# Reordering the Vector engine's schedule at the start of layer 1: residual mixing against the first block's score step

A Trainium2 kernel in raw Bass, reviewed for correctness before it was run.

## The reference

~~~python
import numpy as np
import jax
import jax.numpy as jnp
def _softmax(x, axis=-1):
    return jax.nn.softmax(x, axis=axis)
def _gelu(x):
    return jax.nn.gelu(x, approximate=True)
def _silu(x):
    return jax.nn.silu(x)
def _sigmoid(x):
    return jax.nn.sigmoid(x)
def _layernorm(x, axis=-1, eps=1e-05):
    m = jnp.mean(x, axis=axis, keepdims=True)
    v = jnp.var(x, axis=axis, keepdims=True)
    return (x - m) / jnp.sqrt(v + eps)
def _scatter_add(tgt, idx, src, axis=0):
    return tgt.at[idx].add(src)
def _segment_sum(src, seg, n):
    return jax.ops.segment_sum(src, seg, n)
kernel_name = 'mk_adaln_ffn_d2_seqx_r8_19e266'
def setup_inputs(seed: int=0):
    np.random.seed(seed)
    _w = jnp.asarray
    def _rec_inputs():
        import jax
        import jax.numpy as jnp
        _rk = jax.random.key(seed)
        x = 7.22e-05 + 1 * jax.random.normal(jax.random.fold_in(_rk, 1), (16, 128, 128), jnp.float32)
        _lenS = 128 - jax.random.randint(jax.random.fold_in(_rk, 7), (16,), 0, max(1, 128 // 4) + 1, jnp.int32)
        _lenS2 = 128 - jax.random.randint(jax.random.fold_in(_rk, 8), (16,), 0, max(1, 128 // 4) + 1, jnp.int32)
        fside_BxSxS_0 = 4.13588e-05 + 0.999923 * jax.random.normal(jax.random.fold_in(_rk, 11), (16, 128, 128), jnp.float32)
        itok_B_18_1004 = jax.random.randint(jax.random.fold_in(_rk, 12), (16,), 18, 1005, jnp.int32)
        itok_B_0_2 = jax.random.randint(jax.random.fold_in(_rk, 13), (16,), 0, 3, jnp.int32)
        return (x, fside_BxSxS_0, itok_B_18_1004, itok_B_0_2)
    x, fside_BxSxS_0, itok_B_18_1004, itok_B_0_2 = _rec_inputs()
    def _L0_cond_setup():
        import jax, jax.numpy as jnp
        import numpy as np
        B, L1, L2, DIN, DOUT, H = (8, 128, 128, 128, 128, 16)
        DH = DOUT // H
        SCALE = 1.0 / np.sqrt(DH).astype(np.float32)
        key = jax.random.key(seed)
        ks = jax.random.split(key, 13)
        s = 0.02
        return {'seq1': jax.random.normal(ks[0], (B, L1, DIN), jnp.float32), 'seq2': jax.random.normal(ks[1], (B, L2, DIN), jnp.float32), 'seq_len1': jax.random.randint(ks[2], (B,), 1, L1 + 1, jnp.int32), 'Wq': jax.random.normal(ks[3], (DIN, DOUT), jnp.float32) * s, 'bq': jnp.zeros((DOUT,), jnp.float32), 'Wk': jax.random.normal(ks[4], (DIN, DOUT), jnp.float32) * s, 'bk': jnp.zeros((DOUT,), jnp.float32), 'Wv': jax.random.normal(ks[5], (DIN, DOUT), jnp.float32) * s, 'bv': jnp.zeros((DOUT,), jnp.float32), 'Wo': jax.random.normal(ks[6], (DOUT, DOUT), jnp.float32) * s, 'bo': jnp.zeros((DOUT,), jnp.float32), 'b_prev': jax.random.normal(ks[7], (1, 1, DIN), jnp.float32) * s, 'b_self': jax.random.normal(ks[8], (1, 1, DIN), jnp.float32) * s}
    _L0_cond_all = _L0_cond_setup()
    _L0_cond_in = {k: v for k, v in _L0_cond_all.items() if k in ('Wq', 'bq', 'Wk', 'bk', 'Wv', 'bv', 'Wo', 'bo', 'b_prev', 'b_self')}
    del _L0_cond_all
    def _L0_ffn_setup():
        import jax, jax.numpy as jnp
        import numpy as np
        from jax import lax
        D_MODEL = 128
        D_FF = 512
        NUM_EXPERTS = 24
        TOP_K = 2
        key = jax.random.key(seed)
        ks = jax.random.split(key, 7)
        s1 = 1.0 / np.sqrt(D_MODEL)
        s2 = 1.0 / np.sqrt(D_FF)
        x = jax.random.normal(ks[0], (2, 128, D_MODEL), dtype=jnp.float32)
        gate_w = jax.random.uniform(ks[1], (D_MODEL, NUM_EXPERTS), jnp.float32, -s1, s1)
        gate_b = jax.random.uniform(ks[2], (NUM_EXPERTS,), jnp.float32, -s1, s1)
        w1 = jax.random.uniform(ks[3], (NUM_EXPERTS, D_MODEL, D_FF), jnp.float32, -s1, s1)
        b1 = jax.random.uniform(ks[4], (NUM_EXPERTS, D_FF), jnp.float32, -s1, s1)
        w2 = jax.random.uniform(ks[5], (NUM_EXPERTS, D_FF, D_MODEL), jnp.float32, -s2, s2)
        b2 = jax.random.uniform(ks[6], (NUM_EXPERTS, D_MODEL), jnp.float32, -s2, s2)
        return {'x': x, 'gate_w': gate_w, 'gate_b': gate_b, 'w1': w1, 'b1': b1, 'w2': w2, 'b2': b2}
    _L0_ffn_all = _L0_ffn_setup()
    _L0_ffn_in = {k: v for k, v in _L0_ffn_all.items() if k in ('gate_w', 'gate_b', 'w1', 'b1', 'w2', 'b2')}
    del _L0_ffn_all
    def _L1_cond_setup():
        import jax, jax.numpy as jnp
        import numpy as np
        NEG_INF = -1e+30
        key = jax.random.key(seed)
        k1, k2, k3, k4, k5 = jax.random.split(key, 5)
        B, S, D, A = (16, 128, 128, 32)
        hidden = jax.random.normal(k1, (B, S, D), dtype=jnp.float32)
        W1 = jax.random.normal(k2, (D, A), dtype=jnp.float32) / np.sqrt(D)
        b1 = jax.random.normal(k3, (A,), dtype=jnp.float32) * 0.01
        v = jax.random.normal(k4, (A,), dtype=jnp.float32) / np.sqrt(A)
        prompt_type_ids = jax.random.randint(k5, (B,), 0, 3, dtype=jnp.int32)
        return {'hidden': hidden, 'W1': W1, 'b1': b1, 'v': v, 'prompt_type_ids': prompt_type_ids}
    _L1_cond_all = _L1_cond_setup()
    _L1_cond_in = {k: v for k, v in _L1_cond_all.items() if k in ('W1', 'b1', 'v')}
    del _L1_cond_all
    def _L1_ffn_setup():
        import jax, jax.numpy as jnp
        import numpy as np
        B, S, D = (1, 256, 128)
        E, K, F = (8, 2, 176)
        NS = 2
        SCALE = 2.5
        def _swiglu_mlp(x, wg, wu, wd):
            return jax.nn.silu(x @ wg) * (x @ wu) @ wd
        key = jax.random.key(seed)
        ks = jax.random.split(key, 8)
        s = 0.02
        return {'hidden_states': jax.random.normal(ks[0], (B, S, D), jnp.float32), 'gate_w': jax.random.normal(ks[1], (E, D), jnp.float32) * s, 'w_gate': jax.random.normal(ks[2], (E, D, F), jnp.float32) * s, 'w_up': jax.random.normal(ks[3], (E, D, F), jnp.float32) * s, 'w_down': jax.random.normal(ks[4], (E, F, D), jnp.float32) * s, 'sw_gate': jax.random.normal(ks[5], (D, F * NS), jnp.float32) * s, 'sw_up': jax.random.normal(ks[6], (D, F * NS), jnp.float32) * s, 'sw_down': jax.random.normal(ks[7], (F * NS, D), jnp.float32) * s}
    _L1_ffn_all = _L1_ffn_setup()
    _L1_ffn_in = {k: v for k, v in _L1_ffn_all.items() if k in ('gate_w', 'w_gate', 'w_up', 'w_down', 'sw_gate', 'sw_up', 'sw_down')}
    del _L1_ffn_all
    return {'x': x, 'fside_BxSxS_0': fside_BxSxS_0, 'itok_B_18_1004': itok_B_18_1004, 'itok_B_0_2': itok_B_0_2, 'L0_cond_Wq': _L0_cond_in['Wq'], 'L0_cond_bq': _L0_cond_in['bq'], 'L0_cond_Wk': _L0_cond_in['Wk'], 'L0_cond_bk': _L0_cond_in['bk'], 'L0_cond_Wv': _L0_cond_in['Wv'], 'L0_cond_bv': _L0_cond_in['bv'], 'L0_cond_Wo': _L0_cond_in['Wo'], 'L0_cond_bo': _L0_cond_in['bo'], 'L0_cond_b_prev': _L0_cond_in['b_prev'], 'L0_cond_b_self': _L0_cond_in['b_self'], 'L0_ffn_gate_w': _L0_ffn_in['gate_w'], 'L0_ffn_gate_b': _L0_ffn_in['gate_b'], 'L0_ffn_w1': _L0_ffn_in['w1'], 'L0_ffn_b1': _L0_ffn_in['b1'], 'L0_ffn_w2': _L0_ffn_in['w2'], 'L0_ffn_b2': _L0_ffn_in['b2'], 'L1_cond_W1': _L1_cond_in['W1'], 'L1_cond_b1': _L1_cond_in['b1'], 'L1_cond_v': _L1_cond_in['v'], 'L1_ffn_gate_w': _L1_ffn_in['gate_w'], 'L1_ffn_w_gate': _L1_ffn_in['w_gate'], 'L1_ffn_w_up': _L1_ffn_in['w_up'], 'L1_ffn_w_down': _L1_ffn_in['w_down'], 'L1_ffn_sw_gate': _L1_ffn_in['sw_gate'], 'L1_ffn_sw_up': _L1_ffn_in['sw_up'], 'L1_ffn_sw_down': _L1_ffn_in['sw_down']}
def reference(x, fside_BxSxS_0, itok_B_18_1004, itok_B_0_2, L0_cond_Wq, L0_cond_bq, L0_cond_Wk, L0_cond_bk, L0_cond_Wv, L0_cond_bv, L0_cond_Wo, L0_cond_bo, L0_cond_b_prev, L0_cond_b_self, L0_ffn_gate_w, L0_ffn_gate_b, L0_ffn_w1, L0_ffn_b1, L0_ffn_w2, L0_ffn_b2, L1_cond_W1, L1_cond_b1, L1_cond_v, L1_ffn_gate_w, L1_ffn_w_gate, L1_ffn_w_up, L1_ffn_w_down, L1_ffn_sw_gate, L1_ffn_sw_up, L1_ffn_sw_down):
    import jax
    import jax.numpy as jnp
    def _L0_cond_ref(seq1, seq2, seq_len1, Wq, bq, Wk, bk, Wv, bv, Wo, bo, b_prev, b_self):
        import jax, jax.numpy as jnp
        import numpy as np
        B, L1, L2, DIN, DOUT, H = (8, 128, 128, 128, 128, 16)
        DH = DOUT // H
        SCALE = 1.0 / np.sqrt(DH).astype(np.float32)
        b, l1, _ = seq1.shape
        l2 = seq2.shape[1]
        query = seq2 + b_self
        key = jnp.concatenate([seq1 + b_prev, seq2 + b_self], 1)
        value = jnp.concatenate([seq1, seq2], 1)
        q = (query @ Wq + bq).reshape(b, l2, H, DH).transpose(0, 2, 1, 3)
        k = (key @ Wk + bk).reshape(b, l1 + l2, H, DH).transpose(0, 2, 1, 3)
        v = (value @ Wv + bv).reshape(b, l1 + l2, H, DH).transpose(0, 2, 1, 3)
        score_prev = jnp.einsum('bhqd,bhkd->bhqk', q, k[:, :, :l1]) * SCALE
        score_self = (q * k[:, :, l1:]).sum(-1, keepdims=True) * SCALE
        mask = jnp.arange(l1)[None, :] < seq_len1[:, None]
        score_prev = jnp.where(mask[:, None, None, :], score_prev, -jnp.inf)
        score = jnp.concatenate([score_prev, score_self], -1)
        weights = jax.nn.softmax(score, axis=-1)
        attn = jnp.einsum('bhqk,bhkd->bhqd', weights[..., :-1], v[:, :, :l1])
        attn = attn + weights[..., -1:] * v[:, :, l1:]
        attn = attn.transpose(0, 2, 1, 3).reshape(b, l2, H * DH)
        return attn @ Wo + bo
    def _L0_ffn_ref(x, gate_w, gate_b, w1, b1, w2, b2):
        import jax, jax.numpy as jnp
        import numpy as np
        from jax import lax
        D_MODEL = 128
        D_FF = 512
        NUM_EXPERTS = 24
        TOP_K = 2
        gate_scores = jnp.einsum('bsd,de->bse', x, gate_w) + gate_b
        topk_val, topk_idx = lax.top_k(gate_scores, TOP_K)
        sparse_gates = jax.nn.softmax(topk_val, axis=-1)
        combine = jnp.sum(jax.nn.one_hot(topk_idx, NUM_EXPERTS, dtype=x.dtype) * sparse_gates[..., None], axis=-2)
        h = jax.nn.gelu(jnp.einsum('bsd,edf->besf', x, w1) + b1[None, :, None, :], approximate=False)
        y = jnp.einsum('besf,efd->besd', h, w2) + b2[None, :, None, :]
        out = jnp.einsum('bse,besd->bsd', combine, y)
        return out + x
    def _L1_cond_ref(hidden, W1, b1, v, prompt_type_ids):
        import jax, jax.numpy as jnp
        import numpy as np
        NEG_INF = -1e+30
        B, S, D = hidden.shape
        attn_in = jnp.tanh(jnp.einsum('bsd,da->bsa', hidden, W1) + b1)
        scores = jnp.einsum('bsa,a->bs', attn_in, v)
        idx = jnp.arange(S)
        j = idx[:, None]
        l = idx[None, :]
        prefix_m = l <= j
        postfix_m = l >= j
        cloze_m = l != j
        pt = prompt_type_ids[:, None, None]
        mask = jnp.where(pt == 0, prefix_m[None], jnp.where(pt == 1, postfix_m[None], cloze_m[None]))
        masked_scores = jnp.where(mask, scores[:, None, :], NEG_INF)
        p = jax.nn.softmax(masked_scores, axis=-1)
        cnt = jnp.sum(mask, axis=-1).astype(hidden.dtype)
        pooled = jnp.einsum('bjl,bld->bjd', p, hidden) / cnt[..., None]
        return pooled
    def _L1_ffn_ref(hidden_states, gate_w, w_gate, w_up, w_down, sw_gate, sw_up, sw_down):
        import jax, jax.numpy as jnp
        import numpy as np
        B, S, D = (1, 256, 128)
        E, K, F = (8, 2, 176)
        NS = 2
        SCALE = 2.5
        def _swiglu_mlp(x, wg, wu, wd):
            return jax.nn.silu(x @ wg) * (x @ wu) @ wd
        identity = hidden_states
        x = hidden_states.reshape(-1, hidden_states.shape[-1])
        T = x.shape[0]
        logits = x.astype(jnp.float32) @ gate_w.astype(jnp.float32).T
        scores = jax.nn.softmax(logits, axis=-1)
        topk_w, topk_i = jax.lax.top_k(scores, K)
        topk_w = topk_w / (topk_w.sum(-1, keepdims=True) + 1e-20) * SCALE
        combine = jnp.zeros((T, E), jnp.float32).at[jnp.arange(T)[:, None], topk_i].set(topk_w)
        g = jax.nn.silu(jnp.einsum('td,edf->etf', x, w_gate)) * jnp.einsum('td,edf->etf', x, w_up)
        expert_out = jnp.einsum('etf,efd->etd', g, w_down)
        y = jnp.einsum('te,etd->td', combine, expert_out).astype(x.dtype)
        y = y.reshape(identity.shape)
        return y + _swiglu_mlp(identity, sw_gate, sw_up, sw_down)
    x = x + _L0_ffn_ref(_L0_cond_ref(x, fside_BxSxS_0, itok_B_18_1004, L0_cond_Wq, L0_cond_bq, L0_cond_Wk, L0_cond_bk, L0_cond_Wv, L0_cond_bv, L0_cond_Wo, L0_cond_bo, L0_cond_b_prev, L0_cond_b_self), L0_ffn_gate_w, L0_ffn_gate_b, L0_ffn_w1, L0_ffn_b1, L0_ffn_w2, L0_ffn_b2)
    x = x + _L1_ffn_ref(_L1_cond_ref(x, L1_cond_W1, L1_cond_b1, L1_cond_v, itok_B_0_2), L1_ffn_gate_w, L1_ffn_w_gate, L1_ffn_w_up, L1_ffn_w_down, L1_ffn_sw_gate, L1_ffn_sw_up, L1_ffn_sw_down)
    return x
_drawn_inputs = setup_inputs
def setup_inputs(seed=0):
    import zlib
    import numpy as np
    out = dict(_drawn_inputs(seed))
    spreads = {'L0_cond_bq': (0.0, 0.8),
     'L0_cond_bk': (0.0, 2.0),
     'L0_cond_bv': (0.0, 0.1),
     'L0_cond_bo': (0.0, 0.1)}
    factors = {'fside_BxSxS_0': 8.0,
     'L0_cond_Wq': 8.0,
     'L0_cond_Wk': 8.0,
     'L0_cond_Wv': 6.225,
     'L0_cond_b_prev': 8.0,
     'L0_cond_b_self': 8.0,
     'L0_ffn_gate_b': 3.371,
     'L0_ffn_w1': 4.445,
     'L0_ffn_b1': 5.646,
     'L0_ffn_w2': 3.397,
     'L0_ffn_b2': 8.826,
     'L1_cond_W1': 8.0,
     'L1_cond_b1': 200.0,
     'L1_cond_v': 8.0,
     'L1_ffn_gate_w': 8.0,
     'L1_ffn_w_gate': 8.0,
     'L1_ffn_w_up': 8.0,
     'L1_ffn_w_down': 8.0,
     'L1_ffn_sw_gate': 8.0,
     'L1_ffn_sw_up': 8.0,
     'L1_ffn_sw_down': 8.0}
    for name, (base, spread) in spreads.items():
        noise = np.random.default_rng([zlib.crc32(name.encode()), seed]).standard_normal(out[name].shape)
        drawn = base * np.exp(spread * noise) if base else spread * noise
        out[name] = jnp.asarray(drawn.astype(out[name].dtype))
    for name, factor in factors.items():
        out[name] = (out[name] * factor).astype(out[name].dtype)
    return out
~~~

## The kernel before

This version passed the check below.

Parts that the change does not touch are left out, as marked.

~~~python
from contextlib import ExitStack
import concourse.bass as bass
from concourse import mybir
ALU = mybir.AluOpType
ACT = mybir.ActivationFunctionType
AX_X = mybir.AxisListType.X
F32 = mybir.dt.float32
BF16 = mybir.dt.bfloat16
I32 = mybir.dt.int32
U32 = mybir.dt.uint32
P = 128
B = 16
H = 16
DH = P // H
NG, NJ = 4, 4
SCALE = float(DH) ** -0.5
BIG = 1.0e30
E0, F0 = 24, 512
C0 = F0 // P
RUNS = B + 1
REGION = RUNS * P
RING = 4
TABLE_TILE = 5
RUNS0 = 32
REGION0 = RUNS0 * P
EARLY = 12
DROP = float(2 ** 16)
EXTRA_MIN = B * 2 - E0
EXTRA_MAX = B * 2
EXTRA = EXTRA_MAX + 1
YROWS = B * P * 2 + 1
E1, F1 = 8, 176
FS = 2 * F1
FR = F1 - P
NSH = [(0, 128), (128, 128), (256, 96)]
NS1 = len(NSH)
RW = P + 2
# ... lines 38 to 41 left out
FILL_TILES = 14
FILLS = 10
XS_TILES = FILLS * FILL_TILES
YS1 = B * P * 2
A1 = 32
ROUTE_SCALE = 2.5
BLK = 4
NB = B // BLK
W = BLK * P
def attention_moe_kernel(nc, a, out, xs0_dram, ys_dram, xs1_dram, ys1_dram):
    ctx = ExitStack()
    with ctx:
        def sb(name, shape, dt=F32):
            return ctx.enter_context(nc.sbuf_tensor(name, shape, dt))
        def bank(name):
            return ctx.enter_context(nc.psum_tensor(name, [P, 512], F32))
        def sem(name):
            return ctx.enter_context(nc.semaphore(name))
# ... lines 60 to 376 left out
        VW = DH + 1
# ... lines 378 to 392 left out
        FIRST_CONSTS = 7
        CONSTS = 17
        ALL_CONSTS = CONSTS + 32
        KEYS_MASKED, HEADS_MASKED = 3, 6
        STEPS = B + 6
        LOADS = 6
# ... lines 399 to 1166 left out
        def _(dve):
# ... lines 1168 to 1427 left out
                v.engine_nop().then_inc(plan_ready, 1)
            def gates():
                dve.wait_ge(gap_exp, 1)
                ct.link(v.tensor_scalar(g1[:, :], eg[:, :], 1.0, None, ALU.add))
                ct.link(v.reciprocal(g1[:, :], g1[:, :]))
                ct.link(v.tensor_tensor(g2[:, :], g1[:, :], eg[:, :], ALU.mult))
            across = lambda t: t[:, :].unsqueeze(1).broadcast_to([P, BLK, P])
            along = lambda t, k: t[:, BLK * k:BLK * (k + 1)].unsqueeze(2).broadcast_to([P, BLK, P])
            cb = Chain(chain_b, 5 * NB + 1)
            def pool_bias(n):
                k, stage = n // 5, n % 5
                t, m = poolbias[:, BLK * k:BLK * (k + 1), :], term[:, BLK * k:BLK * (k + 1), :]
                cb.join()
                if stage == 0:
                    cb.add(v.tensor_tensor(t, across(prebias), along(is_pre, k), ALU.mult))
                if stage == 1:
                    cb.add(v.tensor_tensor(m, across(postbias), along(is_post, k), ALU.mult))
                if stage == 3:
                    cb.add(v.tensor_tensor(m, across(clozebias), along(is_cloze, k), ALU.mult))
                if stage in (2, 4):
                    cb.add(v.tensor_tensor(t, t, m, ALU.add))
            dve.wait_ge(biases_in, 16)
            dve.wait_ge(pool_const, ALL_CONSTS)
            words0 = []
            take_xT(0, 0, 0, True)
            for j in range(E0):
                take_xT(j + 1, (j + 1) % RING, (j + 1) // RING, True)
                if j % RING == 0:
                    words0.append(order_word(dve, j // RING))
                if j == TABLE_TILE:
                    read_table()
                if j == TABLE_TILE + 1:
                    gates()
                if j > 0:
                    take_y(j - 1, (j - 1) % RING, (j - 1) // RING, b2_ordered(j - 1))
                if j < 4:
                    plan(j)
                else:
                    pool_bias(j - 4)
            nr = dve.value_load(rounds[0:1, 0:1], min_val=EXTRA_MIN // RING, max_val=EXTRA_MAX // RING)
            first_extra = E0 // RING
            def extra_xT(n, r):
                take_xT(E0 + 1 + RING * n + r, (r + 1) % RING, n + first_extra + (r + 1) // RING, False)
            def keep_weights(word, r):
                e = of_round(word, r)
                v.tensor_copy(w2_r[r], w2_all[:, bass.ds(e, 1), :].rearrange("p o f -> p (o f)")).then_inc(weights_kept, 1)
                v.tensor_copy(b2_r[r], b2_all[:, bass.ds(e, 1), :].rearrange("p o d -> p (o d)")).then_inc(weights_kept, 1)
            def extra_y(n, r):
                j = RING * n + r
                dve.wait_ge(weights_kept, 2 * (j + 2))
                dve.wait_ge(y_out[r], 16 * (n + first_extra))
                dve.wait_ge(xT_ready, E0 + j + 1)
                carry(dve)
                v.tensor_copy(row_r[r][:, :], idx[:, E0 + j:E0 + j + 1] if isinstance(j, int) else idx[:, bass.ds(E0 + j, 1)])
                take_y(E0 + RING * n + r, r, n + first_extra, b2_r[r])
            dve.sem_inc(weights_kept, 2)
            extra_xT(0, 0)
            word = dve.value_load(round_words[0:1, 0:1], min_val=0, max_val=32 ** RING - 1)
            keep_weights(word, 0)
            take_y(E0 - 1, (E0 - 1) % RING, (E0 - 1) // RING, b2_ordered(E0 - 1))
            for r in range(1, RING):
                extra_xT(0, r)
                keep_weights(word, r)
                extra_y(0, r - 1)
            with dve.Fori(1, nr) as n:
                extra_xT(n, 0)
                word = round_word(dve, n)
                keep_weights(word, 0)
                extra_y(n - 1, RING - 1)
                for r in range(1, RING):
                    extra_xT(n, r)
                    keep_weights(word, r)
                    extra_y(n, r - 1)
            extra_y(nr - 1, RING - 1)
            cx = Chain(chain_x, 1000)
            def mixing(k):
                blk = slice(BLK * k, BLK * (k + 1))
                dve.wait_ge(y12_in[k % 2], 16 * (k // 2 + 1))
                dve.wait_ge(xa_ready, k + 1)
                for t in range(BLK):
                    b = BLK * k + t
                    cx.add(v.scalar_tensor_tensor(out=mix1[:, t, :], in0=y12[k % 2][:, t, 0, :], scalar=g1[:, b:b + 1], in1=xr[k % 2][:, t, :],
                                                  op0=ALU.mult, op1=ALU.add))
                cx.join()
                for t in range(BLK):
                    b = BLK * k + t
                    m = v.scalar_tensor_tensor(out=x2[:, b, :], in0=y12[k % 2][:, t, 1, :], scalar=g2[:, b:b + 1], in1=mix1[:, t, :],
                                               op0=ALU.mult, op1=ALU.add)
                m.then_inc(x2_ready, 1)
            def bend(k):
                dve.wait_ge(bend_in_ps, k + 1)
                if k >= 1:
                    dve.wait_ge(pool_exp, k)
                blk = slice(BLK * k, BLK * (k + 1))
                cx.link(v.tensor_tensor(ms[:, :, :], ps_chain[k % 2][:, :].rearrange("p (b l) -> p b l", b=BLK), poolbias[:, blk, :], ALU.add))
                v.tensor_reduce(nm[:, :], ms[:, :, :], AX_X, ALU.max, negate=True).then_inc(bend_ready, 1)
            def weigh(k):
                dve.wait_ge(pool_exp, k + 1)
                if k >= 1:
                    dve.wait_ge(pn_in_ps, k)
                blk = slice(BLK * k, BLK * (k + 1))
                cx.link(v.tensor_tensor(sc_[:, :], psum_[:, :], count[:, blk], ALU.mult))
                cx.link(v.reciprocal(rs_[:, :], sc_[:, :]))
                v.tensor_tensor(pn[:, :, :], pe_[:, :, :], rs_[:, :].unsqueeze(2).broadcast_to([P, BLK, P]), ALU.mult).then_inc(pn_ready, 1)
            def choose(k):
                dve.wait_ge(lg1_in_ps, k + 1)
                if k >= 1:
                    dve.wait_ge(e_done, k)
                    dve.wait_ge(rank1_in_ps, k)
                cx.link(v.tensor_copy(l8[:, :, :].rearrange("p b e -> p (b e)"), ps_chain[k % 2][:, 0:BLK * E1]))
                for t in range(BLK):
                    cx.add(v.max(top1[:, t, :], l8[:, t, :]))
                cx.join()
                for t in range(BLK):
                    cx.add(v.max_index(topi1[:, t, :], top1[:, t, :], l8[:, t, :]))
                v.tensor_tensor(ls10[:, :, E1:E1 + 2], top1[:, :, 0:2], top1[:, :, 0:1].broadcast_to([P, BLK, 2]), ALU.subtract)
                v.tensor_tensor(ls10[:, :, 0:E1], l8[:, :, :], top1[:, :, 0:1].broadcast_to([P, BLK, E1]), ALU.subtract).then_inc(ls_ready, 1)
                cx.join()
                cx.link(v.tensor_copy(topf1[:, :, :], topi1[:, :, 0:2]))
                for n in range(2):
                    cx.add(v.tensor_tensor(oh1[:, :, n, :], iota_e[:, 0:E1].unsqueeze(1).broadcast_to([P, BLK, E1]),
                                           topf1[:, :, n:n + 1].broadcast_to([P, BLK, E1]), ALU.is_equal))
                cx.join()
                v.tensor_tensor(pickb[:, :, :], oh1[:, :, 0, :], oh1[:, :, 1, :], ALU.add).then_inc(picks1_ready, 1)
            def find_places(k):
                r0, d = BLK * E1, ps_chain[k % 2]
                dve.wait_ge(rank1_in_ps, k + 1)
                cx.link(v.tensor_tensor(rank1[:, :, :], d[:, r0:2 * r0].rearrange("p (b e) -> p b e", b=BLK),
                                        held1[:, k, :].unsqueeze(1).broadcast_to([P, BLK, E1]), ALU.add))
                cx.add(v.tensor_tensor(held1[:, k + 1, :], d[:, 2 * r0:2 * r0 + E1], held1[:, k, :], ALU.add))
                for n in range(2):
                    cx.add(v.tensor_tensor(rsel1[:, :, n, :], oh1[:, :, n, :], rank1[:, :, :], ALU.mult))
                cx.join()
                cx.link(v.tensor_reduce(placef1[:, :], rsel1[:, :, :, :].rearrange("p b k e -> p (b k) e"), AX_X, ALU.add))
                v.tensor_copy(places1[:, BLK * k:BLK * (k + 1), :].rearrange("p b k -> p (b k)"), placef1[:, :]).then_inc(places_ready, 1)
            def route_gates(k):
                dve.wait_ge(e_done, k + 1)
                blk = slice(BLK * k, BLK * (k + 1))
                cx.add(v.tensor_reduce(z8[:, :], e10[:, :, 0:E1], AX_X, ALU.add))
                cx.add(v.tensor_tensor(s8[:, :], e10[:, :, E1:E1 + 1].rearrange("p b o -> p (b o)"), e10[:, :, E1 + 1:E1 + 2].rearrange("p b o -> p (b o)"), ALU.add))
                cx.add(v.tensor_scalar(gs1[:, :, :], e10[:, :, E1:E1 + 2], ROUTE_SCALE, None, ALU.mult))
                cx.join()
                cx.link(v.scalar_tensor_tensor(out=s8[:, :], in0=z8[:, :], scalar=1e-20, in1=s8[:, :], op0=ALU.mult, op1=ALU.add))
                cx.link(v.reciprocal(r8[:, :], s8[:, :]))
                for n in range(2):
                    m = v.tensor_tensor(rows[n][:, blk, P + 1:P + 2].rearrange("p b o -> p (b o)"), gs1[:, :, n:n + 1].rearrange("p b o -> p (b o)"),
                                        r8[:, :], ALU.mult)
                m.then_inc(gates1_ready, 1)
            def shared(k, c):
                n, m = NS1 * k + c, NSH[c][1]
                dve.wait_ge(silu_done, n + 1)
                if k > 0:
                    dve.wait_ge(out_acc, k)
                v.tensor_tensor(hsh[c][0:m, :], sg[n % 2][0:m, :], ps_up[n % 2][0:m, :], ALU.mult).then_inc(hsh_ready, 1)
            def shared_sum(k):
                blk = slice(BLK * k, BLK * (k + 1))
                dve.wait_ge(out_acc, k + 1)
                v.tensor_tensor(x2[:, blk, :], ps_rows[k % 2][:, :].rearrange("p (b d) -> p b d", b=BLK), x2[:, blk, :], ALU.add).then_inc(shared_in, 1)
            def order_tiles(part):
                levels, tiles = iota_k[:, 1:LEVELS1 + 1], ntf1[:, NB - 1, :]
                if part == 0:
                    cx.link(v.scalar_tensor_tensor(out=nti1[:, :, :], in0=held1[:, 1:, :], scalar=float(P - 1),
                                                   in1=region1[:, :].unsqueeze(1).broadcast_to([P, NB, E1]), op0=ALU.add, op1=ALU.subtract))
                    cx.link(v.tensor_scalar(nti1[:, :, :], nti1[:, :, :], 7, None, ALU.arith_shift_right))
                    cx.link(v.tensor_copy(ntf1[:, :, :], nti1[:, :, :]))
                    cx.link(v.tensor_tensor(under_level[:, :, :], levels.unsqueeze(2).broadcast_to([P, LEVELS1, E1]),
                                            tiles.unsqueeze(1).broadcast_to([P, LEVELS1, E1]), ALU.min))
                    cx.link(v.tensor_reduce(at_level[:, :], under_level[:, :, :], AX_X, ALU.add))
                    cx.add(v.tensor_scalar(past1[:, :], at_level[:, :], iota_p[:, 0:1], None, ALU.is_le))
                    cx.add(v.scalar_tensor_tensor(out=under1[:, :], in0=at_level[:, :], scalar=iota_p[:, 0:1], in1=at_level[:, :], op0=ALU.is_le, op1=ALU.mult))
                if part == 1:
                    cx.join()
                    cx.add(v.tensor_reduce(lev1[:, :], past1[:, :], AX_X, ALU.add))
                    cx.link(v.tensor_reduce(base1[:, :], under1[:, :], AX_X, ALU.max))
                    cx.add(v.scalar_tensor_tensor(out=turn1[:, :], in0=iota_p[:, 0:1], scalar=1.0, in1=base1[:, :], op0=ALU.add, op1=ALU.subtract))
                    cx.link(v.tensor_scalar(alive1[:, :], tiles, lev1[:, 0:1], None, ALU.is_gt))
                    cx.link(v.tensor_tensor_scan(prefix1[:, :], ones_e[:, 0:E1], alive1[:, :], 0.0, ALU.mult, ALU.add))
                    cx.link(v.scalar_tensor_tensor(out=sel1[:, :], in0=prefix1[:, :], scalar=turn1[:, 0:1], in1=alive1[:, :], op0=ALU.is_equal, op1=ALU.mult))
                    cx.link(v.tensor_tensor(sel1[:, :], sel1[:, :], iota_e[:, 0:E1], ALU.mult))
                    cx.link(v.tensor_reduce(table1[:, 0:1], sel1[:, :], AX_X, ALU.add))
                    v.scalar_tensor_tensor(out=table1[:, 1:2], in0=table1[:, 0:1], scalar=float(RUNS), in1=lev1[:, :], op0=ALU.mult, op1=ALU.add).then_inc(table1_ready, 1)
            def plan1():
                dve.wait_ge(table1_in_ps, 1)
                experts, places = ps_chain[0][0:1, 0:TILES1], ps_chain[0][0:1, P:P + 3 * WORDS1]
                cx.link(v.tensor_tensor(scaled1[:, :].rearrange("p (w t) -> p w t", t=3), places.rearrange("p (w t) -> p w t", t=3),
                                        pow256[:, :].unsqueeze(1).broadcast_to([1, WORDS1, 3]), ALU.mult))
                cx.link(v.tensor_reduce(wordp1[:, :], scaled1[:, :].rearrange("p (w t) -> p w t", t=3), AX_X, ALU.add))
                cx.add(v.tensor_copy(place1[:, :], wordp1[:, :]))
                cx.link(v.tensor_tensor(scaled1[:, 0:TILES1].rearrange("p (w t) -> p w t", t=8), experts.rearrange("p (w t) -> p w t", t=8),
                                        pow8[:, :].unsqueeze(1).broadcast_to([1, TILES1 // 8, 8]), ALU.mult))
                cx.link(v.tensor_reduce(wordf1[:, :], scaled1[:, 0:TILES1].rearrange("p (w t) -> p w t", t=8), AX_X, ALU.add))
                cx.link(v.tensor_copy(words1[:, :], wordf1[:, :]))
                v.engine_nop().then_inc(plan1_ready, 1)
            def bound_blocks():
                cx.link(v.tensor_reduce(most1[:, :], ntf1[:, 0:NB - 1, :], AX_X, ALU.max))
                cx.link(v.tensor_tensor(upto1[:, :, :], ntf1[:, NB - 1, :].unsqueeze(1).broadcast_to([P, NB - 1, E1]),
                                        most1[:, :].unsqueeze(2).broadcast_to([P, NB - 1, E1]), ALU.min))
                cx.link(v.tensor_reduce(bound1[:, :], upto1[:, :, :], AX_X, ALU.add))
                v.tensor_copy(bounds1[:, :], bound1[:, :]).then_inc(bounds1_ready, 1)
            mixing(0)
            cb.join()
            bend(0)
            for t in ht1:
                v.memset(t[:, F1:2 * P], 0.0).then_inc(ht1_zero, 1)
            dve.wait_ge(ht1_zero, 2)
            mixing(1)
            weigh(0)
            mixing(2)
            bend(1)
            choose(0)
            weigh(1)
            find_places(0)
            route_gates(0)
            mixing(3)
            shared(0, 0)
            shared(0, 1)
            choose(1)
            find_places(1)
            bend(2)
            route_gates(1)
            shared(0, 2)
            weigh(2)
            shared_sum(0)
            shared(1, 0)
            bend(3)
            shared(1, 1)
            choose(2)
            weigh(3)
            route_gates(2)
            find_places(2)
            shared(1, 2)
            shared_sum(1)
            choose(3)
            shared(2, 0)
            find_places(3)
            route_gates(3)
            shared(2, 1)
            order_tiles(0)
            shared(2, 2)
            order_tiles(1)
            shared(3, 0)
            plan1()
            shared_sum(2)
            shared(3, 1)
            shared(3, 2)
            shared_sum(3)
            def turned1(j):
                dve.wait_ge(xT1_in_ps, j + 1)
                if j >= 2:
                    dve.wait_ge(gu1_in_ps, j - 1)
                v.tensor_copy(xT1[j % 2][:, :], banks[j % 2][:, 0:P]).then_inc(xT1_ready, 1)
            def hidden1(j):
                dve.wait_ge(silu1_done, j + 1)
                if j >= 2:
                    dve.wait_ge(hT1_in_ps, j - 1)
                v.tensor_tensor(ht1[j % 2][:, 0:F1], sg1[j % 2][:, :], banks[2 + j % 2][:, F1:2 * F1], ALU.mult).then_inc(ht1_ready, 1)
            def result1(j):
                r = j % RING1
                dve.wait_ge(y1_in_ps, j + 1)
                if j >= RING1:
                    dve.wait_ge(y1_sent[r], 16 * (j // RING1))
                dve.wait_ge(xt1_in[r], 16 * (j // RING1 + 1))
                v.tensor_scalar(yb1[r][:, :], banks[6 + j % 2][:, 0:P], xt1[r][:, P + 1:P + 2], None, ALU.mult).then_inc(yb1_ready, 1)
            turned1(0)
            for j in range(TILES1 + 2):
                if j + 1 < TILES1:
                    turned1(j + 1)
                if j < TILES1:
                    hidden1(j)
                if j >= 2:
                    result1(j - 2)
                if j == RING1:
                    bound_blocks()
            for k in range(NB):
                blk = slice(BLK * k, BLK * (k + 1))
                dve.wait_ge(yy_in[k], 16)
                cx.link(v.tensor_tensor(yy[k][:, :, 0, :], yy[k][:, :, 0, :], yy[k][:, :, 1, :], ALU.add))
                dve.wait_ge(shared_in, NB)
                v.tensor_tensor(yy[k][:, :, 0, :], yy[k][:, :, 0, :], x2[:, blk, :], ALU.add).then_inc(ob_ready, 1)
_INS = ['x', 'xfT', 'first_w', 'ints', 'rest_w', 'second_w', 'wgu1', 'wsd', 'wdb1', 'L0_cond_Wo', 'L0_ffn_w1', 'L0_ffn_w2', 'L0_ffn_b2', 'L1_ffn_w_down']
def kernel(**inputs):
    import numpy as _np
    import concourse.bacc as _bacc
    from concourse import mybir as _mybir
    from concourse.bass_utils import run_bass_kernel_spmd as _run
    nc = _bacc.Bacc("TRN2", target_bir_lowering=False, num_devices=1)
    arrays, aps = {}, {}
    laid = {name: _np.asarray(v) for name, v in inputs.items()}
    f32 = _np.float32
    col = lambda name: laid[name].reshape(-1, 1)
    every = lambda name: _np.broadcast_to(laid[name].reshape(1, -1), (P, laid[name].size))
    grouped = lambda w: w.reshape(-1, NG, 2, 2, DH).transpose(0, 2, 1, 3, 4).reshape(-1, P)
    laid["xfT"] = _np.concatenate([laid["x"].transpose(0, 2, 1), laid["fside_BxSxS_0"].transpose(0, 2, 1)], axis=2)
    laid["ints"] = _np.concatenate([every("itok_B_18_1004"), every("itok_B_0_2")], axis=1)
    wo = grouped(laid["L0_cond_Wo"].T).T
    laid["first_w"] = _np.concatenate([laid["L0_cond_Wq"], laid["L0_cond_Wk"], grouped(laid["L0_cond_Wv"]), col("L0_cond_b_prev"),
                                       col("L0_cond_b_self"), col("L0_cond_bk"), col("L0_cond_bq")], axis=1)
    below = lambda rows, w: _np.concatenate([w, _np.zeros((rows - w.shape[0], w.shape[1]), f32)], axis=0)
    laid["rest_w"] = _np.concatenate([wo.T, _np.broadcast_to(col("L0_cond_bo"), (P, P)), laid["L0_ffn_gate_w"], every("L0_cond_bo"),
                                      every("L0_ffn_gate_b"), grouped(laid["L0_cond_bv"].reshape(1, P)).T, below(P, col("L1_cond_b1"))], axis=1)
    laid["second_w"] = _np.concatenate([laid["L1_cond_W1"], laid["L1_ffn_gate_w"].T, laid["L1_ffn_sw_gate"], laid["L1_ffn_sw_up"],
                                        below(P, _np.broadcast_to(col("L1_cond_v"), (A1, P)))], axis=1)
    laid["wgu1"] = _np.concatenate([laid["L1_ffn_w_gate"], laid["L1_ffn_w_up"]], axis=2).transpose(1, 0, 2).reshape(P, E1 * 2 * F1)
    laid["wsd"] = below(NS1 * P, laid["L1_ffn_sw_down"]).reshape(NS1, P, P).transpose(1, 0, 2).reshape(P, NS1 * P)
    laid["L0_cond_Wo"] = wo
    laid["wdb1"] = below(P, laid["L1_ffn_w_down"][:, P:F1].transpose(1, 0, 2).reshape(F1 - P, E1 * P))
    b1 = laid["L0_ffn_b1"].reshape(E0, C0, P).transpose(0, 2, 1)
    laid["L0_ffn_w1"] = _np.concatenate([laid["L0_ffn_w1"], b1], axis=2)
    laid["L0_ffn_w2"] = laid["L0_ffn_w2"].reshape(E0, C0, P, P).transpose(0, 2, 1, 3).reshape(E0, P, F0)
    for name in _INS:
        v = _np.ascontiguousarray(laid[name])
        arrays[f"in_{name}_dram"] = v
        aps[name] = nc.dram_tensor(f"in_{name}_dram", v.shape, _mybir.dt.from_np(v.dtype), kind="ExternalInput").ap()
    out = nc.dram_tensor("out_0_dram", (B, P, P), F32, kind="ExternalOutput").ap()
    xs0 = nc.dram_tensor("layer0_rows", (E0 * REGION0, RW), F32, kind="Internal").ap()
    ys = nc.dram_tensor("layer0_outputs", (YROWS, P), F32, kind="Internal").ap()
    xs1 = nc.dram_tensor("layer1_rows", (XS_TILES * P, RW), F32, kind="Internal").ap()
    ys1 = nc.dram_tensor("layer1_outputs", (YS1 + 1, P), F32, kind="Internal").ap()
    attention_moe_kernel(nc, aps, out, xs0, ys, xs1, ys1)
    r = _run(nc, [arrays], core_ids=[0])
    return r.results[0]["out_0_dram"]
~~~

## The change

The Vector program for layer 1 works block by block: `mixing` forms the layer-0 output, `bend` adds the pooling bias to the scores, and `weigh` normalises. `bend(0)` must wait for other engines to turn `x2` of block 0 into scores in PSUM. The change runs `mixing(1)` before that wait, so the Vector engine does useful work meanwhile and block 1 of `x2` is published earlier.

~~~diff
--- before.py
+++ after.py
@@ -1624,14 +1624,14 @@
                                         most1[:, :].unsqueeze(2).broadcast_to([P, NB - 1, E1]), ALU.min))
                 cx.link(v.tensor_reduce(bound1[:, :], upto1[:, :, :], AX_X, ALU.add))
                 v.tensor_copy(bounds1[:, :], bound1[:, :]).then_inc(bounds1_ready, 1)
             mixing(0)
+            mixing(1)
             cb.join()
             bend(0)
             for t in ht1:
                 v.memset(t[:, F1:2 * P], 0.0).then_inc(ht1_zero, 1)
             dve.wait_ge(ht1_zero, 2)
-            mixing(1)
             weigh(0)
             mixing(2)
             bend(1)
             choose(0)
~~~

## The check

The check is the build for the chip, then a run in the instruction-level simulator with its race detector on. The run must end, and the outputs must be finite and agree with the reference within bounds. The ways it can end:

A. it passes
B. a data race: two accesses to the same memory (SBUF, PSUM or DRAM) that nothing orders, a PSUM bank conflict among them
C. a semaphore race: a wait that different increments can meet, or an increment or clear that is not ordered with a wait and can change what the wait sees
D. deadlock or hang: instructions wait on each other for ever, whether the build finds the cycle, the simulator stops, or the run times out
E. NaN or inf turns up in an output or on the way
F. wrong values: finite, but they differ from the reference by more than the check allows
G. a read of memory that was never written or still holds another tile's data, or an access out of bounds
H. the build refuses the kernel: no space, an operand or instruction that the hardware rules do not allow, or a check of the builder such as low-precision accumulation
I. the chip stops the program with an error

## The review, before the run

The arithmetic is unchanged; only the Vector engine's order moves. `mixing(1)` now directly follows `mixing(0)`, ahead of `cb.join()`, `bend(0)` and the `ht1` memsets. The risks are the ordering that `bend(0)` used to supply, and waits that are now met earlier.

**`mix1`, the place that deserves the least trust.** It is one buffer for every block.
- The second stage of `mixing(0)` reads `mix1[:, t, :]` as `in1`. Only its last instruction signals, through `m.then_inc(x2_ready, 1)`, and nothing on the Vector engine waits for that directly.
- Before, `dve.wait_ge(bend_in_ps, k + 1)` and the `cx.link` in `bend(0)` stood between those reads and the next writes of `mix1`.
- Now the first stage of `mixing(1)` overwrites `mix1` behind only the `y12_in[1]` and `xa_ready` waits, which need not depend on block 0's second stage.
- The hazard is a write after a read on one in-order engine. Each slice is read four Vector instructions before it is overwritten: reads t=0..3, then writes t=0..3.
- The Trainium skill's VectorE page measures stale data for a read after a write on this engine. It describes no later write overtaking an earlier instruction's reads.
- The read-after-write inside each `mixing` keeps its `cx.join()`.
- A detector that demands completion of every earlier same-engine access would report a race here. One that credits in-order streaming would not. The visible code has no other bare case to settle it. The functions carry no same-engine reuse guard of their own, for example on `gs1` in `route_gates`.

**Chain counts.** `mixing(0)` adds 4 and joins. `mixing(1)` adds 4 more and joins on a target 4 higher. `bend(0)` then adds its link. All increments come from one engine in program order. `cb.join()` still precedes `bend(0)`, the first reader of the finished `poolbias`; `mixing` does not touch `poolbias` or `term`.

**Waits that could now deadlock.** `mixing(1)` needs `y12_in[1]` at 16 and `xa_ready` at 2.
- `y12` and `xr` each have two buffers, so block 1 uses slot 1 and need not wait for any consumer of block 0.
- A cycle would need the producer of `xa_ready` 2 or `y12_in[1]` to sit behind `bend_ready` 1. That producer is in the omitted lines.
- The old order ran `mixing(1)` before `weigh(0)`, hence before the wait on `pool_exp` 1. This suggests the producer does not follow the first exponential, but does not prove it.

**`x2_ready` reaches 2 earlier.** It can now do so before `bend(0)` has read its bank.
- `bend(0)` reads `ps_chain[0]` and block 1 uses `ps_chain[1]`, so early block-1 scores do not land on unread block-0 scores.
- Increments stay ordered, with one per block. A later refill gated on `x2_ready` of 1 or 2 still means what it did.
- `x2` is indexed by `b`, so blocks 0 and 1 write disjoint slices.

**`ms`, `nm`, `ht1`.** `bend(0)` is still the first user of `ms` and `nm`. Both `ht1` memsets and `dve.wait_ge(ht1_zero, 2)` still precede every `hidden1`.

**`mixing(2)` after `mixing(1)`.** `bend(0)`, the `ht1_zero` wait and the two links of `weigh(0)` lie between them. That pair is at least as well ordered as before.

**Shapes, initialisation, numerics.** Operands, dtypes and instruction forms are the same. `g1` and `g2` come from the linked `gates()` long before. No new read precedes its write, given the unchanged `y12_in` and `xa_ready` waits. The build sees the same instructions in another order.

The live doubts are the `mix1` overwrite and the hidden producer order. Neither is fully closed by a visible line. In-order execution on one engine makes the first benign on the machine, and the double buffering makes the second unlikely.

Chances: A 54%, B 33%, C 2%, D 7%, E 1%, F 1%, G 1%, H 0.5%, I 0.5%.

Forecast: A

## The result

The version failed with a data race.

~~~text
RaceCondition: Single-core race (core 0)
WRITE(qexp1) without proper synchronization with prior op READ(qexp1) which is DVE instruction #808, but this WRITE is only synchronized with DVE instructions through #807.
Prior Instruction I-10491 : DVE TensorScalarPtr wait:S[chain_x]>=4 out=[dt.float32@w2_all_set:[[12288, 128], [1, 128]]] in=[dt.float32@qexp0_set+128:[[2048, 128], [1, 128]], dt.float32@g2_set:[[16, 128], [1, 1]], dt.float32@qexp1_set:[[2048, 128], [1, 128]]] op0=AluOpType.mult reverse0=False op1=AluOpType.add reverse1=False apply_transpose=False is_tensor_scalar_addr=False is_scalar_tensor_tensor=True is_tensor_tensor_scan=False negate_second_output=False 
Current Instruction I-10497 : DVE TensorScalarPtr wait:S[xa_ready]>=2 out=[dt.float32@qexp1_set:[[2048, 128], [1, 128]]] in=[dt.float32@qexp0_set+1024:[[2048, 128], [1, 128]], dt.float32@g1_set+4:[[16, 128], [1, 1]], dt.float32@xr1_set:[[512, 128], [1, 128]]] op0=AluOpType.mult reverse0=False op1=AluOpType.add reverse1=False apply_transpose=False is_tensor_scalar_addr=False is_scalar_tensor_tensor=True is_tensor_tensor_scan=False negate_second_output=False  update:S[chain_x]++1
~~~

## The repair

A later version passed the same check. Against the failing version:

~~~diff
--- before.py
+++ after.py
@@ -1498,18 +1498,20 @@
                     extra_xT(n, r)
                     keep_weights(word, r)
                     extra_y(n, r - 1)
             extra_y(nr - 1, RING - 1)
             cx = Chain(chain_x, 1000)
             def mixing(k):
                 blk = slice(BLK * k, BLK * (k + 1))
                 dve.wait_ge(y12_in[k % 2], 16 * (k // 2 + 1))
                 dve.wait_ge(xa_ready, k + 1)
+                if k >= 1:
+                    dve.wait_ge(x2_ready, k)
                 for t in range(BLK):
                     b = BLK * k + t
                     cx.add(v.scalar_tensor_tensor(out=mix1[:, t, :], in0=y12[k % 2][:, t, 0, :], scalar=g1[:, b:b + 1], in1=xr[k % 2][:, t, :],
                                                   op0=ALU.mult, op1=ALU.add))
                 cx.join()
                 for t in range(BLK):
                     b = BLK * k + t
                     m = v.scalar_tensor_tensor(out=x2[:, b, :], in0=y12[k % 2][:, t, 1, :], scalar=g2[:, b:b + 1], in1=mix1[:, t, :],
                                                op0=ALU.mult, op1=ALU.add)
~~~

## Why

**The lines.** `mixing(k)` has two stages. The first writes `mix1[:, t, :]` for four values of t, then `cx.join()` runs. The second reads the same slices as `in1`. The second-stage instructions carry no chain increment; only the last one signals, through `m.then_inc(x2_ready, 1)`. `mix1` is one buffer for all blocks. The change makes `mixing(0)` and `mixing(1)` adjacent, so block 1 overwrites slices that block 0 has just read, with no wait for those reads.

**Matching the message.**
- The prior instruction, I-10491, waits for `S[chain_x]>=4`. `cx` is created just above `mixing`, and `mixing(0)` makes four `cx.add` calls before its join, so this is the second stage.
- Its output starts `w2_all_set`, its scalar starts `g2_set`, and its in0 is `qexp0_set+128`, which is slot 1 of row t = 0. It is therefore `mixing(0)` second stage, t = 0. In the message, `qexp1_set` holds `mix1`, `qexp0_set` holds `y12` and `w2_all_set` holds `x2`.
- The current instruction, I-10497, waits for `S[xa_ready]>=2`, takes scalar `g1_set+4` (b = 4), and reads `qexp0_set+1024`, which is 4 × 2 × 128 elements along. It is `mixing(1)` first stage, t = 0.
- Both name `qexp1_set` with no offset, so they touch `mix1[:, 0, :]`.

The last wait on Vector work before the overwrite is the join inside `mixing(0)`. It covers the four first-stage writes and none of the second-stage reads. This fits "only synchronized with DVE instructions through #807" when the read is #808. By the same message, neither `y12_in[1]` nor `xa_ready >= 2` carries any proof that #808 has finished.

**What ordered it before.** Between the two calls stood `cb.join()`, `bend(0)`, the two `ht1` memsets and `dve.wait_ge(ht1_zero, 2)`. The last of these can be followed on visible lines alone: the memsets follow block 0's reads on the same engine, increment `ht1_zero`, and are waited for before `mixing(1)`. `bend(0)` also waited for `bend_in_ps`, which presumably follows from `x2_ready`; its producer is left out. `Chain` is left out too, so exactly what a link orders is not shown.

**The repair.** `if k >= 1: dve.wait_ge(x2_ready, k)` precedes the first-stage writes. For k = 1 the wait is met only when the last second-stage instruction of `mixing(0)` has completed. The passing run shows that the checker takes this completion to cover the three earlier reads on the same engine as well. It is a real completion wait, so it cures the missing order and does not merely hide it. The shown difference leaves the new call order in place.

For k = 2 and k = 3 the same line looks redundant in this order. After `mixing(1)` come `bend(0)`, the `ht1_zero` wait and `weigh(0)`; after `mixing(2)` come `bend(1)`, `choose(0)` and more. No run with the wait at k = 1 only is shown.

**Not settled.** The message reports one conflict. The t = 1 to 3 slices have the same missing order, but no message names them.

## On a chip

Harm on a chip is not shown. The Trainium skill's VectorE page measures stale data without a semaphore for a read after a write on this engine, and says a next op that is not held starts before the pipeline has emptied. It reports nothing on a write after an earlier instruction's read, and here the writer comes four Vector instructions after the reader, so only the checker's objection is established.

## The review in hindsight

The review named the cause exactly, down to the buffer, the two stages and the missing wait, and gave B 33%, but it chose A.

The deciding step was "In-order execution on one engine makes the first benign on the machine". That is a claim about the chip, which the skill page does not settle. The check includes a race detector, and that an in-order queue would count for it as ordering was assumed, not shown.

The supporting remark was "The functions carry no same-engine reuse guard of their own, for example on `gs1` in `route_gates`." It is too wide, since `pool_bias` begins with a `cb.join()` of its own, and it does not look at the call order. Between `route_gates(0)` and `route_gates(1)` the calls run `mixing(3)` and `choose(1)`, both with `cx.join()`, so `gs1` is covered by waits supplied from outside. In the same way, `dve.wait_ge(ht1_zero, 2)` covered `mix1` before the change. The remark that no other bare case is visible was a reason to expect a race: each reuse checked above had a completion wait in between, and the change moved the ones for `mix1` behind the overwrite.

The deadlock doubt was reasonable given the omitted producers. The repaired version passes with the early `mixing(1)`, so that order does complete.

## What to carry to other kernels

When a call is moved ahead of a wait, list every scratch buffer it shares with the call it now follows, and check that some completion wait still covers the earlier call's last reads. Look for that guard in the call order as well as inside the functions, since an unrelated wait may have been supplying it. The race detector here did not accept program order on one engine as ordering between an earlier read and a later overwrite; in the repaired version it accepted a wait on the increment of the last reader.
